# A change to a kernel

A Trainium2 kernel in raw Bass. Each change is traced through the code before it is run; then its result is given, and at the end why.

## The inputs

From the reference program:

~~~python
kernel_name = 'mk_vit_tower_d1_tok_img768_r4_8af5f6'
~~~

The reference program's inputs, by name, type and shape:

~~~text
x: float32 [32, 3, 96, 96]
L0_tok_proj_w: float32 [192, 768]
L0_tok_proj_b: float32 [192]
L0_attn_ww1: float32 [2304, 192]
L0_attn_ww2: float32 [192, 768]
L0_attn_bb2: float32 [192]
L0_attn_sx1: float32 []
L0_attn_zx1: float32 []
L0_attn_sw1: float32 []
L0_attn_zw1: float32 []
L0_attn_sq: float32 []
L0_attn_zq: float32 []
L0_attn_sk: float32 []
L0_attn_zk: float32 []
L0_attn_sa: float32 []
L0_attn_za: float32 []
L0_attn_sv: float32 []
L0_attn_zv: float32 []
L0_attn_sx2: float32 []
L0_attn_zx2: float32 []
L0_attn_sw2: float32 []
L0_attn_zw2: float32 []
L0_ffn_Wg: float32 [192, 4]
L0_ffn_bg: float32 [4]
L0_ffn_W1: float32 [4, 192, 768]
L0_ffn_b1: float32 [4, 768]
L0_ffn_W2: float32 [4, 768, 192]
L0_ffn_b2: float32 [4, 192]
~~~

## The kernel

This version passes the check below. Parts that the changes do not touch are left out, as marked.

~~~python
from contextlib import ExitStack
import concourse.bass as bass
from concourse import mybir
F32 = mybir.dt.float32
BF16 = mybir.dt.bfloat16
F16 = mybir.dt.float16
I16 = mybir.dt.int16
I32 = mybir.dt.int32
U32 = mybir.dt.uint32
ALU = mybir.AluOpType
ACT = mybir.ActivationFunctionType
AX = mybir.AxisListType
P = 128
ROUND = 1.5 * 2.0 ** 23
QMAX = 15.0
# ... lines 16 to 22 stand in the diff
    _, TT, KE, _ = patches_d.shape
    T = TT * P
    E = proj_w_d.shape[2]
    EC = E // 2
    TAIL = E - P
    NTOK = 36
    IMGS = T // NTOK
    PAIRS = IMGS // 2
    HEADS, DH = 12, 64
    INNER = HEADS * DH
    HB = INNER // P
    _, NEXP, HM = b1_d.shape
    HID = HM * P
    CH = 288
    CI = CH // NTOK
    CHUNKS = T // CH
    PPC = PAIRS // CHUNKS
    HT = HEADS * NTOK
    TRI = 3
    TR = TRI * NTOK
    TRIS = HEADS // TRI
    G3 = HEADS // (2 * TRI)
    SG = 2 * TRIS
# ... lines 46 to 52 stand in the diff
    ROW = IDX + 4
    HI, LO = 2 * E, 2 * E + 2 * P
    QG, VG = HB // 2, PPC
    with ExitStack() as ctx:
        def sb(name, shape, dt=F32):
            return ctx.enter_context(nc.sbuf_tensor(name, shape, dt))
        def sem(name):
            return ctx.enter_context(nc.semaphore(name))
        def psum(name, shape):
            return ctx.enter_context(nc.psum_tensor(name, shape, F32))
        lin_bank = [psum(f"lin_bank{i}", [P, 2, 512]) for i in range(2)]
        score_bank = psum("score_bank", [P, 512])
# ... lines 65 to 71 stand in the diff
        slotT_bank = [score_bank[:], probT_bank[:]]
        down_bank = [head_bank[:, 0], head_bank[:, 1]]
        count_bank = lin_bank[0][:, 1, 0:(TT + 1) * 4].rearrange("p (t e) -> p t e", e=4)
        gate_bank = lin_bank[1][:, 1, 0:TT * 4].rearrange("p (t e) -> p t e", e=4)
        patches = sb("patches", [P, TT, KE, P])
        proj_w = sb("proj_w", [P, KE, E])
        proj_b = sb("proj_b", [P, E])
        bb2 = sb("bb2", [P, E])
        quant = sb("quant", [P, 16])
        early = sb("early", [P, 6 * INNER])
        ww1 = early[0:EC].rearrange("p (c n) -> p c n", c=2)
        ww1q = sb("ww1q", [EC, 2, 3 * INNER], BF16)
        ww2 = sb("ww2", [P, HB, E])
        ww2q = sb("ww2q", [P, HB, E], BF16)
# ... lines 86 to 91 left out
        ident = sb("ident", [P, P])
        identb = sb("identb", [P, P], BF16)
        identh = sb("identh", [P, P], F16)
        before = sb("before", [P, P], BF16)
        ones = sb("ones", [P, P], BF16)
        row = sb("row", [P, TT, ROW])
        row16 = row[:].rearrange("p t n -> p (t n)").bitcast(F16).rearrange("p (t n) -> p t n", t=TT)
# ... lines 99 to 102 left out
        rstd = sb("rstd", [P, TT])
# ... lines 104 to 106 left out
        xint = sb("xint", [P, 2, E], I16)
        xq = sb("xq", [P, TT, E], BF16)
        xqT = sb("xqT", [EC, 2, IMGS, DH], BF16)
        qint = sb("qint", [P, G3, CI, TRI, NTOK], I16)
# ... lines 111 to 113 left out
        q_slots = q[:, :, 0:QROW].rearrange("p b (x s n) -> p b x s n", x=G3 * CI, n=NTOK)
# ... lines 115 to 119 left out
        mx = sb("mx", [P, 2, SG])
        den = sb("den", [P, 2, SG])
        rden = sb("rden", [P, 2, SG])
        dif = sb("dif", [P, 2, SG * NTOK])
        ex = sb("ex", [P, 2, SG * NTOK])
        aint = sb("aint", [P, 2, SG * NTOK], I16)
        aq = sb("aq", [P, 2, SG * NTOK], BF16)
        aT = sb("aT", [P, 2, HT], BF16)
# ... lines 128 to 135 stand in the diff
        tile_no = sb("tile_no", [P, SLOT_TILES])
        logit = sb("logit", [P, TT, NEXP])
        isbest = sb("isbest", [P, TT, NEXP])
        best = sb("best", [P, TT])
        onehot = sb("onehot", [P, TT + 1, NEXP], BF16)
        ntile = sb("ntile", [P, NEXP], I32)
        first = sb("first", [P, NEXP])
        prod = sb("prod", [P, NEXP, NEXP])
        place = sb("place", [P, TT, NEXP])
        slot = sb("slot", [P, TT], I32)
        slot_f = sb("slot_f", [P, TT])
        started = sb("started", [P, SLOT_TILES, NEXP])
        expert = sb("expert", [P, SLOT_TILES], I32)
        expert_f = sb("expert_f", [P, SLOT_TILES])
        region = sb("region", [P, NEXP], BF16)
        tile_row = sb("tile_row", [P, SLOT_TILES])
        start_of = sb("start_of", [P, SLOT_TILES, NEXP])
# ... lines 153 to 155 left out
        b1 = sb("b1", [P, NEXP, HM])
        b2 = sb("b2", [P, NEXP, E])
        w1 = sb("w1", [P, NEXP, 3, HID], F16)
        w2 = early[:].bitcast(F16).rearrange("p (e m s n) -> p e m s n", e=NEXP, s=2, m=HM)
        warm = sb("warm", [1, 1])
        flat = patches[:].rearrange("p t k n -> p (t k n)")
        w1f = flat[:, 0:NEXP * 2 * HID].rearrange("p (e c n) -> p e c n", e=NEXP, c=2)
        w2f = [proj_w[:], ww2[:]] + [flat[:, x * HM * E:(x + 1) * HM * E].rearrange("p (m n) -> p m n", m=HM) for x in range(2)]
# ... lines 164 to 175 left out
        yo = late[:, y0:y0 + YB * E].rearrange("p (b n) -> p b n", b=YB)
        hres = late[:, y0 + YB * E:y0 + (YB + 2) * E].rearrange("p (b n) -> p b n", b=2)
        g0 = y0 + (YB + 2) * E
        g = late[:, g0:g0 + 2 * HID].rearrange("p (b m n) -> p b m n", b=2, m=HM)
        slots_d = nc.dram_tensor("slots", (SLOTS, ROW), F32).ap()
        (quant_in, proj_in, bias_in, bb2_in, ww2_in, gate_in, b12_in, blank_out,
         scattered) = map(sem, (
             "quant_in", "proj_in", "bias_in", "bb2_in", "ww2_in", "gate_in", "b12_in",
             "blank_out", "scattered"))
        stored = [sem(f"stored{b}") for b in range(YB)]
        w1_in = [sem(f"w1_in{e}") for e in range(NEXP)]
        w2_in = [sem(f"w2_in{e}") for e in range(NEXP)]
        patch_in = [sem(f"patch_in{t}") for t in range(TT)]
        ww1_in = [sem(f"ww1_in{s}") for s in range(3)]
        xs_in = [sem(f"xs_in{j}") for j in range(SLOT_TILES)]
        pool_step, nought_ok, ident_ok, pad_ok, qpad_ok, blank_ok, const_ok, setup, scales_ok, psum_clear = map(sem, (
            "pool_step", "nought_ok", "ident_ok", "pad_ok", "qpad_ok", "blank_ok", "const_ok", "setup", "scales_ok", "psum_clear"))
        w_int, w_quant, emb_ps, h_ok, stat_ok, aggr_ok, var_ok, rstd_ok, rscale_ok, norm_ok, xq_ok = map(sem, (
            "w_int", "w_quant", "emb_ps", "h_ok", "stat_ok", "aggr_ok", "var_ok", "rstd_ok", "rscale_ok",
            "norm_ok", "xq_ok"))
        hb_ok, xqT_ps, xqT_ok = map(sem, ("hb_ok", "xqT_ps", "xqT_ok"))
        lin_ps, lin_int, q_ok, k_ok, v_ok = map(sem, ("lin_ps", "lin_int", "q_ok", "k_ok", "v_ok"))
# ... lines 198 to 205 stand in the diff
            "slotT_ps", "slotT_ok", "up_ps", "g_ok", "ghi_ok", "glo_ok", "down_ps", "res_ok", "y_ok"))
        STEPS = PAIRS - 1
        def lin_groups(i):
# ... lines 209 to 224 left out
        def tiles_at(i, delay):
            return [t for t in range(TT) if i - delay == 4 + min(2 * t, PAIRS - 2)]
        lin_no, lin_order = {}, []
        for i in [-1, -0.5] + list(range(STEPS)):
# ... lines 229 to 231 left out
        SPLITS = [(1, e, c) for e in range(NEXP) for c in range(2)] + [(2, e, c) for e in range(NEXP) for c in range(2)]
        EARLY = 2 * NEXP
# ... lines 234 to 259 left out
        def _(sp):
# ... lines 261 to 271 left out
            sp.dma_start(gate_w[:], gate_w_d).then_inc(gate_in, 16)
            sp.dma_start(gate_b[:], gate_b_d.partition_broadcast(P)).then_inc(gate_in, 16)
            for e in range(NEXP):
                sp.wait_ge(emb_ps, 2 * e + 2)
                sp.dma_start(w1f[:, e, 0], w1_d[0:P, e]).then_inc(w1_in[e], 16)
                for half in range(2):
                    sp.dma_start(w1f[half * TAIL:(half + 1) * TAIL, e, 1], w1_d[P:E, e]).then_inc(w1_in[e], 16)
# ... lines 279 to 282 left out
            for b in range(BLANKS):
                sp.dma_start(slots_d[b * tiles * P:(b + 1) * tiles * P, :].rearrange("(j p) n -> p j n", p=P),
                             blank[:].unsqueeze(1).to_broadcast([P, tiles, ROW])).then_inc(blank_out, 16)
            for e in range(NEXP):
# ... lines 287 to 303 left out
        def _(pool):
            gp = nc.gpsimd
# ... lines 306 to 310 left out
            gp.memset(nought[:], 0.0).then_inc(nought_ok, 1)
            step(gp.memset(ident[:], 0.0))
            step(gp.affine_select(out=ident[:], in_=ident[:], compare_op=ALU.not_equal, fill=1.0, base=0,
                                  pattern=[[-1, P]], channel_multiplier=1))
            gp.tensor_copy(identb[:], ident[:]).then_inc(ident_ok, 1)
            gp.tensor_copy(identh[:], ident[:]).then_inc(ident_ok, 1)
            gp.memset(nhalf[:], -0.5).then_inc(ident_ok, 1)
            pool.wait_ge(ident_ok, 3)
            step(gp.memset(blank[:, 0:IDX], 0.0))
            gp.iota(blank[:, IDX:ROW].bitcast(I32), pattern=[[0, 4]], base=T, channel_multiplier=1).then_inc(blank_ok, 1)
            gp.iota(row[:, :, IDX:ROW].bitcast(I32), pattern=[[P, TT], [0, 4]], base=0,
                    channel_multiplier=1).then_inc(blank_ok, 1)
            gp.memset(row[:, :, IDX - TAIL // 2:IDX], 0.0).then_inc(const_ok, 1)
            step(gp.memset(before[:], 1.0))
# ... lines 325 to 330 stand in the diff
                if e:
                    gp.memset(earlier[:, e, 0:e], 1.0).then_inc(const_ok, 1)
                gp.memset(earlier[:, e, e:], 0.0).then_inc(const_ok, 1)
            for j in range(SLOT_TILES):
                gp.memset(tile_no[:, j:j + 1], float(j)).then_inc(const_ok, 1)
                gp.memset(tile_row[:, j:j + 1], float(j * P - T)).then_inc(const_ok, 1)
            for e in range(NEXP):
                gp.memset(region[:, e:e + 1], float(e * TT)).then_inc(const_ok, 1)
            def add_bias(t):
# ... lines 340 to 342 left out
                gp.tensor_tensor(row[:, t, 0:E], row[:, t, 0:E], bb2[:], ALU.add).then_inc(hb_ok, 1)
            for t in range(TT):
                pool.wait_ge(var_ok, t + 1)
                gp.tensor_tensor(rstd[:, t:t + 1], veps[:, t:t + 1], nhalf[:], ALU.pow).then_inc(rstd_ok, 1)
# ... lines 347 to 349 left out
            def scale(t):
                pool.wait_ge(var_ok, TT + t + 1)
                gp.tensor_tensor(rstd[:, t:t + 1], veps[:, t:t + 1], nhalf[:], ALU.pow).then_inc(rstd_ok, 1)
            def scatter(w, t0, t1):
                if w == 0:
                    pool.wait_ge(blank_out, 16 * BLANKS)
                    pool.wait_ge(const_ok, NCONST)
                pool.wait_ge(xlo_ok, t1)
                pool.wait_ge(xhi_ok, 2 * t1)
                pool.wait_ge(slot_ok, w + 1)
                for t in range(t0, t1):
                    gp.indirect_dma_start(out=slots_d, out_offset=bass.IndirectOffsetOnAxis(ap=slot[:, t:t + 1], axis=0),
                                          in_=row[:, t, :], in_offset=None,
                                          bounds_check=SLOTS - 1, oob_is_err=False).then_inc(scattered, 16)
            for t in range(6):
# ... lines 365 to 374 stand in the diff
                pool.wait_ge(y_ok, j + 1)
                gp.indirect_dma_start(out=out_d, out_offset=bass.IndirectOffsetOnAxis(
                                          ap=xs(j)[:, IDX:IDX + 1].bitcast(I32), axis=0),
# ... lines 378 to 382 left out
        def _(act):
# ... lines 384 to 391 left out
            def tokens_T(c):
                act.wait_ge(xqT_ps, c + 1)
                off = c * CH % P
                a.copy(xqT[:, :, c * CI:(c + 1) * CI, 0:NTOK],
                       xqT_bank[:, :, off:off + CH].rearrange("p c (i n) -> p c i n", n=NTOK)).then_inc(xqT_ok, 1)
            def linear(x):
                kind, c, n = x
                j = lin_no[x]
                bank = lin_bank[j % 2]
# ... lines 401 to 415 left out
                a.activation(qint[:, :, :, n], bank[:, :, 0:CH].rearrange(
                                 "p g (i n) -> p g i n", n=NTOK), ACT.Copy, scale=rq).then_inc(lin_int, 1)
# ... lines 418 to 429 left out
            def output(p):
                act.wait_ge(o_ps, p + 1)
                if p == 0:
                    act.wait_ge(w_quant, len(WCH))
                if p >= 4 and p % 2 == 0:
                    act.wait_ge(o_ok, p // 2 - 1)
                dst = oint[:, p // 2 % 2, :, (p % 2) * 2 * NTOK:(p % 2 + 1) * 2 * NTOK]
                a.activation(dst.rearrange("p m (r n) -> p r m n", r=2),
                             head_bank[:, :, 0:HB * NTOK].rearrange("p r (m n) -> p r m n", m=HB),
                             ACT.Copy, scale=ro).then_inc(o_int, 1)
            def norm_high(t):
                act.wait_ge(xn_ok, t + 1)
                a.copy(row16[:, t, HI:HI + E], xn[:, t % 2]).then_inc(xhi_ok, 1)
                a.copy(row16[:, t, HI + E:HI + 2 * P], xn[:, t % 2, P:E]).then_inc(xhi_ok, 1)
            def probs_T(p):
                act.wait_ge(aT_ps, p + 1)
# ... lines 446 to 456 stand in the diff
            pads = xqT[:].rearrange("p c i n -> p (c i n)").bitcast(F32)
            a.copy(pads, nought[0:EC].to_broadcast([EC, pads.shape[1]])).then_inc(pad_ok, 1)
            act.wait_ge(scales_ok, 1)
# ... lines 460 to 473 left out
            for i in range(STEPS):
# ... lines 475 to 480 left out
                if 2 <= i < CHUNKS:
                    tokens_T(i)
                if i >= 2:
# ... lines 484 to 516 stand in the diff
            a.activation(warm[:], nhalf[0:1], ACT.Gelu)
            act.wait_ge(b12_in, 32)
            act.wait_ge(expert_ok, 1)
            experts = load_experts(mybir.EngineType.Activation)
            def slots_T(j):
# ... lines 522 to 525 left out
                a.copy(xT[:, j % 3], bank.rearrange("p (s n) -> p s n", s=4)).then_inc(slotT_ok, 1)
# ... lines 527 to 539 left out
        def _(dve):
# ... lines 541 to 546 left out
            def mul(out, x, y):
                step(d.tensor_tensor(out, x, y, ALU.mult))
            d.memset(probT_bank[:], 0.0).then_inc(psum_clear, 1)
# ... lines 550 to 552 left out
            step(d.tensor_scalar(zr[:], zero, ROUND, ROUND, ALU.add, ALU.subtract))
            step(d.tensor_scalar(lo[:], zr[:], -1.0, None, ALU.mult))
            step(d.tensor_scalar(hi[:], zr[:], -1.0, QMAX, ALU.mult, ALU.add))
# ... lines 556 to 563 left out
            d.tensor_tensor(so, scl[:, X2:X2 + 1], scl[:, W2Q:W2Q + 1], ALU.mult).then_inc(scales_ok, 1)
# ... lines 565 to 572 left out
            def moments(t, n):
                d.bn_stats(stats[:, n % 2], row[:, t, 0:E]).then_inc(stat_ok, 1)
# ... lines 575 to 577 left out
            def guard(t, n):
                dve.wait_ge(aggr_ok, n + 1)
                d.tensor_scalar(veps[:, t:t + 1], mv[:, t, 1:2], EPS, None, ALU.add).then_inc(var_ok, 1)
            def token_scale(t):
                dve.wait_ge(rstd_ok, t + 1)
                d.tensor_tensor(rscale[:, t:t + 1], rstd[:, t:t + 1], inv[:, X1:X1 + 1], ALU.mult).then_inc(rscale_ok, 1)
            def round_tokens(t):
                dve.wait_ge(rscale_ok, t + 1)
                d.tensor_scalar(xint[:, t % 2], row[:, t, 0:E], mv[:, t, 0:1], rscale[:, t:t + 1],
                                ALU.subtract, ALU.mult).then_inc(norm_ok, 1)
# ... lines 588 to 613 left out
            def split_low(n):
# ... lines 615 to 617 left out
                d.scalar_tensor_tensor(wlo[rows], w[rows], WSCALE, whi[rows], ALU.mult, ALU.subtract).then_inc(wlo_ok, 1)
            def row_max(i):
                dve.wait_ge(s_ps, i + 1)
                d.tensor_reduce(mx[0:TR, i % 2], groups(score_bank[0:TR, 0:SG * NTOK]), AX.X, ALU.max).then_inc(mx_ok, 1)
            def less_max(i):
# ... lines 623 to 625 left out
                d.tensor_tensor(groups(dif[0:TR, i % 2]), groups(score_bank[0:TR, 0:SG * NTOK]),
                                mx[0:TR, i % 2].unsqueeze(2).to_broadcast([TR, SG, NTOK]),
                                ALU.subtract).then_inc(dif_ok, 1)
            for t in range(TT):
# ... lines 630 to 635 left out
                d.tensor_tensor(row[:, t, 0:E], emb_bank[t][:, 0:E], proj_b[:], ALU.add).then_inc(h_ok, 1)
# ... lines 637 to 658 left out
            def each_expert(x, n):
                return x.unsqueeze(2).to_broadcast([P, n, NEXP])
            def each_tile(x, n):
                return x.unsqueeze(1).to_broadcast([P, n, NEXP])
            done = {}
            def routing(ins, name, w):
                routed[0] += 1
                done[name, w] = routed[0]
                ins.then_inc(route, 1)
# ... lines 668 to 680 stand in the diff
                routing(d.tensor_reduce(best[:, ts], logit[:, ts], AX.X, ALU.max), "best", w)
            def marked(w):
                ts, n = wave(w)
                dve.wait_ge(route, done["best", w])
                routing(d.tensor_tensor(isbest[:, ts], logit[:, ts], each_expert(best[:, ts], n), ALU.is_equal), "marked", w)
            def ranked(w):
                ts, n = wave(w)
                dve.wait_ge(route, done["marked", w])
                routing(d.tensor_tensor(logit[:, ts], isbest[:, ts], each_tile(prio[:], n), ALU.mult), "ranked", w)
            def best_rank(w):
                ts, n = wave(w)
                dve.wait_ge(route, done["ranked", w])
                routing(d.tensor_reduce(best[:, ts], logit[:, ts], AX.X, ALU.max), "best_rank", w)
            def picked(w):
                ts, n = wave(w)
                dve.wait_ge(route, done["best_rank", w])
                d.tensor_tensor(onehot[:, ts], logit[:, ts], each_expert(best[:, ts], n), ALU.is_equal).then_inc(onehot_ok, 1)
            def placed(w):
                ts, n = wave(w)
                dve.wait_ge(onehot_ok, w + 1)
                dve.wait_ge(count_ps, w + 1)
                routing(d.tensor_tensor(place[:, ts], count_bank[:, ts], onehot[:, ts], ALU.mult), "placed", w)
            def summed(w):
                ts, n = wave(w)
                dve.wait_ge(route, done["placed", w])
                routing(d.tensor_reduce(slot_f[:, ts], place[:, ts], AX.X, ALU.add), "summed", w)
            def slotted(w):
                ts, n = wave(w)
                dve.wait_ge(route, done["summed", w])
                d.tensor_copy(slot[:, ts], slot_f[:, ts]).then_inc(slot_ok, 1)
            def row_sum(p):
                dve.wait_ge(ex_ok, p + 1)
                d.tensor_reduce(den[0:TR, p % 2], groups(ex[0:TR, p % 2]), AX.X, ALU.add).then_inc(den_ok, 1)
# ... lines 714 to 716 left out
            def product(p):
                dve.wait_ge(rden_ok, p + 1)
                d.scalar_tensor_tensor(groups(aint[0:TR, p % 2]), groups(ex[0:TR, p % 2]), inv[0:TR, AQ:AQ + 1],
                                       rden[0:TR, p % 2].unsqueeze(2).to_broadcast([TR, SG, NTOK]),
                                       ALU.mult, ALU.mult).then_inc(aint_ok, 1)
            def clip_probs(p):
                dve.wait_ge(aint_ok, p + 1)
                if p >= 2:
                    dve.wait_ge(aT_ps, p - 1)
                clip(aq[0:TR, p % 2], aint[0:TR, p % 2], AQ, TR).then_inc(aq_ok, 1)
            def clip_outputs(n):
                dve.wait_ge(o_int, 2 * n + 2)
                clip(oT[:, :, n * 4 * NTOK:(n + 1) * 4 * NTOK], oint[:, n % 2], X2).then_inc(o_ok, 1)
            def project(t):
                dve.wait_ge(pr_ps, t + 1)
                dve.wait_ge(hb_ok, t + 1)
                d.scalar_tensor_tensor(row[:, t, 0:E], proj_bank[t], so, row[:, t, 0:E],
                                       ALU.mult, ALU.add).then_inc(h2_ok, 1)
            def row_moments(t):
                dve.wait_ge(h2_ok, t + 1)
                moments(t, TT + t)
# ... lines 738 to 744 stand in the diff
            def norm_low(t):
                dve.wait_ge(xhi_ok, 2 * t + 2)
                d.tensor_tensor(row16[:, t, LO:LO + E], xn[:, t % 2], row16[:, t, HI:HI + E],
                                ALU.subtract).then_inc(xlo_ok, 1)
            for i in range(STEPS):
                new, old = i >= 1, i >= 1
                p = i - 1
                for t in tiles_at(i, 1):
# ... lines 753 to 758 stand in the diff
                    less_max(i)
                if i == 1:
                    token_scale(TT - 1)
# ... lines 762 to 765 left out
                for t in tiles_at(i, 1):
                    project(t)
# ... lines 768 to 771 left out
                if i >= 4 and i % 2 == 0:
                    clip_outputs(i // 2 - 2)
                for x in values[:1]:
                    linear(x)
                for t in tiles_at(i, 1):
# ... lines 777 to 779 left out
                for x in values[1:]:
                    linear(x)
                for t in tiles_at(i, 2):
# ... lines 783 to 789 stand in the diff
                for t in tiles_at(i, 1):
                    variance(t, TT + t)
                for x in clipped:
                    if x[0] != "v":
                        linear(x)
                for t in tiles_at(i, 1):
                    guard(t, TT + t)
                if i < STEPS - 1:
                    for n in splits_at(i - 1):
                        if n < IN_STEPS:
                            split_low(n)
            row_max(15)
# ... lines 802 to 821 stand in the diff
            variance(5, TT + 5)
# ... lines 823 to 858 stand in the diff
            ranked(2)
            best_rank(2)
            picked(2)
# ... lines 862 to 864 left out
            rstep(d.tensor_scalar(ntile[:], count_bank[:, TT], 1.0 / P, (P - 1) / 2 / P, ALU.mult, ALU.add))
            rstep(d.tensor_tensor(prod[:], earlier[:], each_tile(ntile[:], NEXP), ALU.mult))
            rstep(d.tensor_reduce(first[:], prod[:], AX.X, ALU.add))
            rstep(d.tensor_tensor(started[:], each_expert(tile_no[:], SLOT_TILES), each_tile(first[:], SLOT_TILES),
                                  ALU.is_ge))
            rstep(d.tensor_reduce(expert_f[:], started[:], AX.X, ALU.add))
            rstep(d.tensor_tensor(start_of[:], started[:], each_tile(first[:], SLOT_TILES), ALU.mult))
            rstep(d.tensor_reduce(first_of[:], start_of[:], AX.X, ALU.max))
            rstep(d.scalar_tensor_tensor(at_row[:], expert_f[:], float(T), tile_row[:], ALU.mult, ALU.add))
            d.scalar_tensor_tensor(slot_row[:], first_of[:], -float(P), at_row[:], ALU.mult, ALU.add).then_inc(slot_row_ok, 1)
            d.tensor_scalar(expert[:], expert_f[:], -1.0, None, ALU.add).then_inc(expert_ok, 1)
# ... lines 876 to 880 left out
            def residual(j):
                d.tensor_tensor(hres[:, j % 2], xs(j)[:, 0:E],
                                b2[:, bass.ds(experts[j], 1), :].rearrange("p e n -> p (e n)"), ALU.add).then_inc(res_ok, 1)
            def finish(j):
# ... lines 885 to 888 left out
                d.scalar_tensor_tensor(yo[:, j % YB], down_bank[j % 2][:, 0:E], 1.0 / WSCALE, hres[:, j % 2],
                                       ALU.mult, ALU.add).then_inc(y_ok, 1)
# ... lines 891 to 896 left out
            def g_low(j, half):
                ms = slice(half * HM // 2, (half + 1) * HM // 2)
                dve.wait_ge(ghi_ok, 2 * j + half + 1)
                d.tensor_tensor(gs[:, j % 2, 1, ms], g[:, j % 2, ms], gs[:, j % 2, 0, ms],
                                ALU.subtract).then_inc(glo_ok, 1)
# ... lines 902 to 913 left out
        def _(pe):
            mm = nc.tensor.matmul
            def embed(t):
# ... lines 917 to 919 left out
                for kc in range(KE):
                    last = mm(emb_bank[t][:, 0:E], patches[:, t, kc], proj_w[:, kc], start=kc == 0, stop=kc == KE - 1)
                last.then_inc(emb_ps, 1)
            def tokens_T(c):
# ... lines 924 to 926 left out
                for x in range(3):
                    t = c * CH // P + x
                    for h in range(2):
                        last = nc.tensor.transpose(xqT_bank[:, h, x * P:(x + 1) * P], xq[:, t, h * EC:(h + 1) * EC], identb[:])
                last.then_inc(xqT_ps, 1)
            def linear(x, keep=False):
                kind, c, n = x
                j = lin_no[x]
                bank = lin_bank[j % 2]
                if j >= 2:
                    pe.wait_ge(lin_int, j - 1)
                if keep:
                    mm(bank[:, 0], ones[:], ww2q[:].rearrange("p m n -> p (m n)")[:, 0:512], start=True, stop=True)
# ... lines 940 to 942 left out
                for half in range(2):
                    for kc in range(2):
                        if kind == "v":
                            p, w0 = c * PPC + n, 2 * INNER + half * INNER // 2
                            last = mm(bank[:, half, 0:INNER // 2], xqT[:, kc, 2 * p:2 * p + 2, :].rearrange("p i n -> p (i n)"),
                                      ww1q[:, kc, w0:w0 + INNER // 2], start=kc == 0, stop=kc == 1)
                        else:
                            m = HB + 2 * n + half if kind == "k" else n + QG * half
                            last = mm(bank[:, half, 0:CH], ww1q[:, kc, m * P:(m + 1) * P],
                                      xqT[:, kc, c * CI:(c + 1) * CI, 0:NTOK], start=kc == 0, stop=kc == 1)
                last.then_inc(lin_ps, 1)
            def scores(p):
# ... lines 955 to 960 left out
                for par in range(2):
                    i = 2 * r + par
                    cols = slice(i * NTOK, (i + 1) * NTOK)
                    for g in range(G3):
                        for tri in range(2):
                            s0 = ((par * G3 + g) * 2 + tri) * NTOK
                            for x in range(2):
                                part = 2 * tri + x
                                q0 = (g * CI + i) * 4 * TR + part * TR
                                last = mm(score_bank[:, s0:s0 + NTOK], q[:, c % 2, q0:q0 + P],
                                          k[:, c % 2, TRI * g + tri + x, cols], start=x == 0, stop=x == 1)
                last.then_inc(s_ps, 1)
            def probs_T(p):
# ... lines 974 to 982 stand in the diff
                    for par in range(2):
                        sg = par * TRIS + n
                        last = nc.tensor.transpose(dst[64 * par:64 * par + NTOK, n * TR:(n + 1) * TR],
                                                   aq[0:TR, p % 2, sg * NTOK:(sg + 1) * NTOK], identb[0:TR, 0:TR])
                last.then_inc(aT_ps, 1)
            def attend(p):
                pe.wait_ge(aT_ok, p + 1)
                pe.wait_ge(v_ok, p + 1)
                if p == 0:
                    pe.wait_ge(h_ok, TT)
                if p >= 1:
                    pe.wait_ge(o_int, p)
                for m in range(HB):
                    for hp in range(2):
                        for par in range(2):
                            rows = slice(64 * par, 64 * par + NTOK)
                            h = 2 * m + hp
                            last = mm(head_bank[DH * hp:DH * hp + DH, par, m * NTOK:(m + 1) * NTOK],
                                      v[rows, p % VB, h * DH:(h + 1) * DH],
                                      aT[rows, p % 2, h * NTOK:(h + 1) * NTOK], start=True, stop=True)
                last.then_inc(o_ps, 1)
            def project(t):
                if 1 <= t < TT - 4:
                    pe.wait_ge(h2_ok, t)
                if t >= TT - 4:
                    pe.wait_ge(lin_int, len(lin_order))
                pe.wait_ge(dif_ok, min(5 + 2 * t, PAIRS))
                pe.wait_ge(o_ok, -(-(t + 1) * P // (4 * NTOK)))
                pe.wait_ge(w_quant, len(WCH))
                for m in range(HB):
# ... lines 1013 to 1035 stand in the diff
                t0, t1 = WAVES[w]
                end = t1 + (t1 == TT)
                pe.wait_ge(onehot_ok, w + 1)
                pe.wait_ge(const_ok, NCONST)
# ... lines 1040 to 1043 left out
                mm(bank[:, t0:end], before[:], onehot[:, t0:end], start=True, stop=False)
                for t in range(end - 1):
                    s = max(t0, t + 1)
                    mm(bank[:, s:end], ones[:], onehot[:, t:t + 1].to_broadcast([P, end - s, NEXP]), start=False, stop=False)
                mm(bank[:, t0:t1], ones[:],
                   region[:].unsqueeze(1).to_broadcast([P, t1 - t0, NEXP]), start=False, stop=True).then_inc(count_ps, 1)
# ... lines 1050 to 1064 left out
                    scores(0)
            for x in lin_groups(-0.5):
                linear(x)
            for i in range(STEPS):
                pe.wait_ge(dif_ok, i + 1)
# ... lines 1070 to 1075 stand in the diff
                for x in lin_groups(i)[:1]:
                    linear(x, KEEP_FROM <= i < KEEP_TO)
                if 2 <= i < CHUNKS:
                    pe.wait_ge(aT_ok, i - 1)
                    tokens_T(i)
                for t in tiles_at(i, 0):
                    if i < STEPS - 1:
                        project(t)
                if i >= 2:
# ... lines 1085 to 1120 stand in the diff
            count(2)
            def pieces(x):
                return [x[:, HI:HI + P], x[:, LO:LO + P], x[:, HI + P:HI + 2 * P], x[:, LO + P:LO + 2 * P]]
            def slots_T(j):
# ... lines 1125 to 1128 left out
                for s, x in enumerate(pieces(xs(j).bitcast(F16))):
                    last = nc.tensor.transpose(out[:, s], x, identh[:])
                last.then_inc(slotT_ps, 1)
# ... lines 1132 to 1141 left out
            def up(j, m):
# ... lines 1143 to 1145 left out
                for x, (part, piece) in enumerate(PASSES):
                    last = mm(up_bank[n % 4][:, 0:P], up_weights(j, part, m), xT[:, j % 3, piece],
                              start=x == 0, stop=x == len(PASSES) - 1)
                last.then_inc(up_ps, 1)
            def down(j, m, following):
# ... lines 1151 to 1155 left out
                mm(down_bank[j % 2][:, 0:E], gs[:, j % 2, 0, m], we[:, 0:E], start=m == 0, stop=False)
                mm(down_bank[j % 2][:, 0:E], gs[:, j % 2, 0, m], we[:, E:2 * E], start=False, stop=False)
# ... lines 1158 to 1161 left out
                elif j + 1 < SLOT_TILES:
                    down_address(j + 1, 0)
                last = mm(down_bank[j % 2][:, 0:E], gs[:, j % 2, 1, m], we[:, 0:E], start=False, stop=m == HM - 1)
                if m == HM - 1:
# ... lines 1166 to 1172 stand in the diff
                for x in range(m):
                    mm(lin_bank[0][:, 0], ones[:], ww2q[:].rearrange("p m n -> p (m n)")[:, 0:512], start=True, stop=True)
            slots_T(0)
            slots_T(1)
# ... lines 1177 to 1239 left out
~~~

## The check

Each version is built for the chip and then run in the instruction-level simulator with its race detector on. The run must end, and the outputs must be finite and agree with the reference within bounds. A version can fail by a data race, a semaphore race, a deadlock, NaN or inf, wrong values, a read of memory that it has not written, or a refusal by the build. The simulator fills memory that was never written with NaN and refuses most reads of bytes that still belong to an earlier tile. The race detector takes semaphore waits and drains, with what follows from them, as order. Queue order serves between TensorE's matmuls and transposes, except in the row-tile case below; on another engine it does not order a compute instruction's write after an earlier compute instruction's read, whatever the distance. It also counts as data races, when nothing orders them, two engines on one PSUM bank and 32-partition quadrant, reads included; two matmuls from different row tiles of one tiling mode into one bank and quadrant; and two Pool instructions in which different Q7 cores both read or both write the same 16 partitions, the cores being counted from each operand's start partition. A wait on an engine's compute instruction covers its earlier compute instructions. Most reads of SBUF or PSUM bytes last written under another tensor's name are refused, padding included.

## Change 1, to the kernel above

~~~diff
--- before.py
+++ after.py
@@ -16,7 +16,7 @@
 EPS = 1e-5
 WSCALE = 64.0
 YB = 4
-NCONST = 3 + 4 + 3 + 4 + 12 + 1 + 12 + 4
+NCONST = 3 + 4 + 3 + 4 + 12 + 1 + 12 + 4 + 1
 X1, W1Q, QQ, KQ, AQ, VQ, X2, W2Q = range(8)
 def vit_kernel(nc, patches_d, proj_w_d, proj_b_d, quant_d, ww1_d, ww2_d, bb2_d,
                gate_w_d, gate_b_d, w1_d, b1_d, w2_d, b2_d, out_d):
@@ -46,7 +46,7 @@
     SLOT_TILES = (T + NEXP * (P - 1)) // P
     SLOTS = (NEXP - 1) * T + SLOT_TILES * P
     BLANKS = 3
-    GATES_AT = 12
+    CENTRE_AT, GATES_AT = 5, 12
     KEEP_FROM, KEEP_TO = 2, 9
     WAVES = [(0, 5), (5, 7), (7, TT)]
     IDX = 2 * E + TAIL
@@ -65,7 +65,8 @@
         probT_bank = psum("probT_bank", [P, 512])
         head_bank = psum("head_bank", [P, 2, 512])
         proj_bank = [score_bank[:, SG * NTOK:SG * NTOK + E]] * (TT - 4) + [lin_bank[0][:, 0, 0:E], lin_bank[1][:, 0, 0:E], score_bank[:, 0:E], head_bank[:, 1, 0:E]]
-        xnT_bank = [probT_bank[:, 256:512]] * 4 + [lin_bank[1][:, 0, 0:256]] + [probT_bank[:, 256:512]] * (TT - 6) + [lin_bank[0][:, 0, 0:256]]
+        rowT_bank = [probT_bank[:, 256:512]] * 4 + [lin_bank[1][:, 0, 0:256], probT_bank[:, 256:512], head_bank[:, 0, 0:256], probT_bank[:, 256:512], lin_bank[0][:, 0, 0:256]]
+        centre_bank = score_bank[0:EC, SG * NTOK + E:SG * NTOK + E + 4]
         emb_bank = [head_bank[:, 0], head_bank[:, 1], score_bank[:]] * 2 + [head_bank[:, 0], head_bank[:, 1], head_bank[:, 0]]
         xqT_bank = probT_bank[0:EC].bitcast(BF16)[:, 0:2 * 3 * P].rearrange("p (c n) -> p c n", c=2)
         up_bank = [lin_bank[i // 2][:, i % 2] for i in range(4)]
@@ -128,8 +129,10 @@
         oint = sb("oint", [P, 2, HB, 4 * NTOK], I16)
         oT = sb("oT", [P, HB, T], BF16)
         xn = sb("xn", [P, 2, E])
-        xnT = sb("xnT", [EC, 3, 2, P])
+        rowT = sb("rowT", [EC, 3, 2, P])
         gate_w = sb("gate_w", [EC, 2, NEXP])
+        gate_c = sb("gate_c", [EC, 2, NEXP])
+        averager = sb("averager", [EC, EC])
         gate_b = sb("gate_b", [P, NEXP])
         prio = sb("prio", [P, NEXP])
         earlier = sb("earlier", [P, NEXP, NEXP])
@@ -198,8 +201,9 @@
         s_ps, mx_ok, dif_ok, ex_ok, den_ok, rden_ok, aint_ok, aq_ok = map(sem, (
             "s_ps", "mx_ok", "dif_ok", "ex_ok", "den_ok", "rden_ok", "aint_ok", "aq_ok"))
         aT_ps, aT_ok, o_ps, o_int, o_ok = map(sem, ("aT_ps", "aT_ok", "o_ps", "o_int", "o_ok"))
-        pr_ps, h2_ok, xn_ok, xhi_ok, xlo_ok, xnT_ps, xnT_ok, gate_ps = map(sem, (
-            "pr_ps", "h2_ok", "xn_ok", "xhi_ok", "xlo_ok", "xnT_ps", "xnT_ok", "gate_ps"))
+        pr_ps, h2_ok, xn_ok, xhi_ok, xlo_ok, rowT_ps, rowT_ok, gate_ps = map(sem, (
+            "pr_ps", "h2_ok", "xn_ok", "xhi_ok", "xlo_ok", "rowT_ps", "rowT_ok", "gate_ps"))
+        centre_ps, gate_c_ok, scaled_ok = map(sem, ("centre_ps", "gate_c_ok", "scaled_ok"))
         whi_ok, wlo_ok, route, onehot_ok, count_ps, logit_ok, slot_ok, slot_row_ok, expert_ok = map(sem, (
             "whi_ok", "wlo_ok", "route", "onehot_ok", "count_ps", "logit_ok", "slot_ok", "slot_row_ok", "expert_ok"))
         slotT_ps, slotT_ok, up_ps, g_ok, ghi_ok, glo_ok, down_ps, res_ok, y_ok = map(sem, (
@@ -325,6 +329,7 @@
             gp.affine_select(out=before[:], in_=before[:], compare_op=ALU.is_gt, fill=0.0, base=0,
                              pattern=[[1, P]], channel_multiplier=-1).then_inc(const_ok, 1)
             gp.memset(ones[:], 1.0).then_inc(const_ok, 1)
+            gp.memset(averager[:], 1.0 / E).then_inc(const_ok, 1)
             gp.memset(onehot[:, TT], 0.0).then_inc(const_ok, 1)
             for e in range(NEXP):
                 gp.memset(prio[:, e:e + 1], float(NEXP - e)).then_inc(const_ok, 1)
@@ -365,10 +370,10 @@
                 scale(t)
             scatter(0, 0, 1)
             scale(6)
-            scatter(0, 1, 2)
+            scatter(0, 1, 3)
             pool.wait_ge(var_ok, 2 * TT)
             gp.tensor_tensor(rstd[:, 7:TT], veps[:, 7:TT], nhalf[:].to_broadcast([P, 2]), ALU.pow).then_inc(rstd_ok, 2)
-            scatter(0, 2, 5)
+            scatter(0, 3, 5)
             scatter(1, 5, 7)
             scatter(2, 7, TT)
             for j in range(SLOT_TILES):
@@ -446,11 +451,11 @@
                 if p >= 2:
                     act.wait_ge(o_ps, p - 1)
                 a.copy(aT[:, p % 2], probT_bank[:, 0:HT // 2].bitcast(BF16)).then_inc(aT_ok, 1)
-            def norm_T(t):
-                act.wait_ge(xnT_ps, t + 1)
+            def row_T(t):
+                act.wait_ge(rowT_ps, t + 1)
                 if t >= 3:
                     act.wait_ge(gate_ps, t - 2)
-                a.copy(xnT[:, t % 3], xnT_bank[t][0:EC].rearrange("p (c n) -> p c n", c=2)).then_inc(xnT_ok, 1)
+                a.copy(rowT[:, t % 3], rowT_bank[t][0:EC].rearrange("p (c n) -> p c n", c=2)).then_inc(rowT_ok, 1)
             act.wait_ge(nought_ok, 1)
             blocks = q[:].rearrange("p b n -> p (b n)").bitcast(F32)
             a.copy(blocks, nought[:].to_broadcast([P, blocks.shape[1]])).then_inc(qpad_ok, 1)
@@ -484,33 +489,31 @@
                     output(i - 2)
                 for x in lin_groups(i)[1:]:
                     linear(x)
-                if i < STEPS - 1:
-                    for t in tiles_at(i, 2):
-                        norm_high(t)
+                for t in tiles_at(i, 3):
+                    norm_high(t)
                 if i >= 1:
                     probs_T(i - 1)
-                for t in tiles_at(i, 3):
-                    norm_T(t)
+                for t in tiles_at(i, 2):
+                    row_T(t)
                 for n in splits_at(i):
                     split_high(n)
             exponential(15)
             output(13)
-            norm_T(4)
             probs_T(14)
+            output(14)
             norm_high(4)
             probs_T(15)
-            output(14)
             output(15)
+            row_T(5)
+            row_T(6)
             norm_high(5)
             split_high(12)
+            norm_high(6)
+            row_T(7)
+            row_T(8)
             split_high(13)
-            norm_high(6)
-            norm_T(5)
-            norm_T(6)
             norm_high(7)
             norm_high(8)
-            norm_T(7)
-            norm_T(8)
             split_high(14)
             split_high(15)
             act.wait_ge(const_ok, 1)
@@ -668,13 +671,23 @@
             def wave(w):
                 t0, t1 = WAVES[w]
                 return slice(t0, t1), t1 - t0
+            def centre_gate():
+                dve.wait_ge(gate_in, 32)
+                dve.wait_ge(centre_ps, 1)
+                d.tensor_tensor(gate_c[:], gate_w[:], centre_bank.unsqueeze(1).to_broadcast([EC, 2, NEXP]),
+                                ALU.subtract).then_inc(gate_c_ok, 1)
+            def scaled(w):
+                ts, n = wave(w)
+                dve.wait_ge(gate_ps, ts.stop)
+                dve.wait_ge(rstd_ok, TT + ts.stop)
+                d.tensor_tensor(logit[:, ts], gate_bank[:, ts], each_expert(rstd[:, ts], n), ALU.mult).then_inc(scaled_ok, 1)
             def biased(w):
                 ts, n = wave(w)
                 if w == 0:
                     dve.wait_ge(gate_in, 32)
                     dve.wait_ge(const_ok, NCONST)
-                dve.wait_ge(gate_ps, ts.stop)
-                d.tensor_tensor(logit[:, ts], gate_bank[:, ts], each_tile(gate_b[:], n), ALU.add).then_inc(logit_ok, 1)
+                dve.wait_ge(scaled_ok, w + 1)
+                d.tensor_tensor(logit[:, ts], logit[:, ts], each_tile(gate_b[:], n), ALU.add).then_inc(logit_ok, 1)
             def best_of(w):
                 ts, n = wave(w)
                 dve.wait_ge(logit_ok, w + 1)
@@ -738,7 +751,6 @@
             def norm(t):
                 dve.wait_ge(rstd_ok, TT + t + 1)
                 if t >= 2:
-                    dve.wait_ge(xnT_ps, t - 1)
                     dve.wait_ge(xlo_ok, t - 1)
                 d.tensor_scalar(xn[:, t % 2], row[:, t, 0:E], mv[:, t, 0:1], rstd[:, t:t + 1],
                                 ALU.subtract, ALU.mult).then_inc(xn_ok, 1)
@@ -753,6 +765,8 @@
                     dve.wait_ge(pr_ps, t + 1)
                 if new:
                     row_max(i)
+                if i == CENTRE_AT + 1:
+                    centre_gate()
                 if old:
                     row_sum(p)
                 if new:
@@ -783,7 +797,7 @@
                     norm(t)
                 if i == STEPS - 1:
                     clip_probs(p)
-                for t in tiles_at(i, 3):
+                for t in tiles_at(i, 4):
                     norm_low(t)
                 if old and i < STEPS - 1:
                     clip_probs(p)
@@ -802,20 +816,20 @@
             row_sum(14)
             less_max(15)
             inverse(14)
+            scaled(0)
             product(14)
+            biased(0)
             clip_probs(14)
+            best_of(0)
             row_sum(15)
+            marked(0)
             inverse(15)
+            ranked(0)
             product(15)
+            best_rank(0)
+            clip_probs(15)
+            picked(0)
             clip_outputs(6)
-            clip_probs(15)
-            norm_low(4)
-            biased(0)
-            best_of(0)
-            marked(0)
-            ranked(0)
-            best_rank(0)
-            picked(0)
             project(5)
             row_moments(5)
             placed(0)
@@ -823,36 +837,39 @@
             summed(0)
             guard(5, TT + 5)
             slotted(0)
-            clip_outputs(7)
-            norm(5)
             project(6)
             row_moments(6)
-            norm_low(5)
+            norm_low(4)
             variance(6, TT + 6)
+            clip_outputs(7)
             guard(6, TT + 6)
+            norm(5)
             project(7)
             row_moments(7)
+            norm(6)
             variance(7, TT + 7)
-            norm(6)
             project(8)
             row_moments(8)
-            norm_low(6)
+            norm_low(5)
             variance(8, TT + 8)
             dve.wait_ge(aggr_ok, 2 * TT)
             d.tensor_scalar(veps[:, 7:TT], mv[:, 7:TT, 1], EPS, None, ALU.add).then_inc(var_ok, 2)
-            norm(7)
-            norm(8)
+            norm_low(6)
+            scaled(1)
             biased(1)
             best_of(1)
             marked(1)
             ranked(1)
+            norm(7)
             best_rank(1)
+            norm(8)
             picked(1)
-            norm_low(7)
-            norm_low(8)
             placed(1)
             summed(1)
             slotted(1)
+            norm_low(7)
+            norm_low(8)
+            scaled(2)
             biased(2)
             best_of(2)
             marked(2)
@@ -974,9 +991,9 @@
                 pe.wait_ge(aq_ok, p + 1)
                 if p >= 1:
                     pe.wait_ge(aT_ok, p)
-                for t in tiles_at(p, 3):
-                    if p < STEPS:
-                        pe.wait_ge(xnT_ok, t + 1)
+                for t in tiles_at(p, 2):
+                    if t < 4:
+                        pe.wait_ge(rowT_ok, t + 1)
                 pe.wait_ge(xqT_ok, min(max(2, p + 2), CHUNKS))
                 dst = probT_bank[:, 0:HT // 2].bitcast(BF16)
                 for n in range(TRIS):
@@ -1013,23 +1030,31 @@
                     last = mm(proj_bank[t], oT[:, m, t * P:(t + 1) * P], ww2q[:, m], start=m == 0,
                               stop=m == HB - 1)
                 last.then_inc(pr_ps, 1)
-            def norm_T(t):
-                if 1 <= t < TT - 1:
-                    pe.wait_ge(xnT_ok, t)
-                pe.wait_ge(xn_ok, t + 1)
+            def row_T(t):
+                if 1 <= t < TT - 1 and t != 6:
+                    pe.wait_ge(rowT_ok, t)
+                pe.wait_ge(h2_ok, t + 1)
+                if t == 6:
+                    pe.wait_ge(o_int, PAIRS)
                 for c in range(2):
-                    last = nc.tensor.transpose(xnT_bank[t][0:EC, c * P:(c + 1) * P],
-                                               xn[:, t % 2, c * EC:(c + 1) * EC], ident[:])
-                last.then_inc(xnT_ps, 1)
+                    last = nc.tensor.transpose(rowT_bank[t][0:EC, c * P:(c + 1) * P],
+                                               row[:, t, c * EC:(c + 1) * EC], ident[:])
+                last.then_inc(rowT_ps, 1)
+            def centre_gate():
+                pe.wait_ge(gate_in, 32)
+                pe.wait_ge(const_ok, NCONST)
+                for c in range(2):
+                    last = mm(centre_bank, averager[:], gate_w[:, c], start=c == 0, stop=c == 1)
+                last.then_inc(centre_ps, 1)
             def gate(t):
-                pe.wait_ge(xnT_ok, t + 1)
-                pe.wait_ge(gate_in, 32)
+                pe.wait_ge(rowT_ok, t + 1)
+                pe.wait_ge(gate_c_ok, 1)
                 pe.wait_ge(lin_int, len(lin_order))
                 for w, (t0, t1) in enumerate(WAVES):
                     if w and t0 <= t < t1:
-                        pe.wait_ge(logit_ok, w)
+                        pe.wait_ge(scaled_ok, w)
                 for c in range(2):
-                    last = mm(gate_bank[:, t], xnT[:, t % 3, c], gate_w[:, c],
+                    last = mm(gate_bank[:, t], rowT[:, t % 3, c], gate_c[:, c],
                               start=c == 0, stop=c == 1)
                 last.then_inc(gate_ps, 1)
             def count(w):
@@ -1070,6 +1095,8 @@
                 for t in tiles_at(i, 1):
                     pe.wait_ge(h2_ok, t + 1)
                 scores(i + 1)
+                if i == CENTRE_AT:
+                    centre_gate()
                 if i == KEEP_FROM:
                     pe.wait_ge(w_quant, len(WCH))
                     pe.wait_ge(const_ok, NCONST)
@@ -1085,36 +1112,35 @@
                     attend(i - 2)
                 for x in lin_groups(i)[1:]:
                     linear(x, KEEP_FROM <= i < KEEP_TO)
-                for t in tiles_at(i, 3):
+                if i == GATES_AT:
+                    for t in range((GATES_AT - 6) // 2):
+                        gate(t)
+                for t in tiles_at(i, 2):
                     pe.wait_ge(aT_ok, i - 1)
-                    norm_T(t)
+                    row_T(t)
                 if i >= 1:
                     probs_T(i - 1)
-                for t in tiles_at(i, 4):
-                    if i > GATES_AT:
-                        gate(t)
-                if i == GATES_AT:
-                    for t in range((GATES_AT - 8) // 2 + 1):
+                if i > GATES_AT:
+                    for t in tiles_at(i, 3):
                         gate(t)
             attend(13)
-            norm_T(4)
+            project(5)
+            gate(4)
             probs_T(14)
-            gate(4)
+            attend(14)
             probs_T(15)
-            attend(14)
-            project(5)
+            pe.wait_ge(rowT_ok, 5)
+            project(6)
             attend(15)
             count(0)
-            project(6)
+            row_T(5)
+            row_T(6)
             project(7)
             project(8)
-            pe.wait_ge(aT_ok, PAIRS)
-            norm_T(5)
-            norm_T(6)
             gate(5)
             gate(6)
-            norm_T(7)
-            norm_T(8)
+            row_T(7)
+            row_T(8)
             count(1)
             gate(7)
             gate(8)
@@ -1166,7 +1192,7 @@
                     last.then_inc(down_ps, 1)
             pe.wait_ge(expert_ok, 1)
             experts = load_experts(mybir.EngineType.PE)
-            pe.wait_ge(xnT_ok, TT)
+            pe.wait_ge(rowT_ok, TT)
             pe.wait_ge(h2_ok, TT)
             for n, m in enumerate([2, 2, 2, 2, 2, 2]):
                 pe.wait_ge(wlo_ok, IN_STEPS + n + 1)
~~~

### Trace

1. The diff in order.
- NCONST gains 1. CENTRE_AT = 5 is added.
- xnT_bank becomes rowT_bank; tile 5 stays in probT_bank, tile 6 moves to head_bank[:, 0]. centre_bank is score_bank[0:96, 480:484].
- xnT becomes rowT; gate_c and averager are new. The semaphores centre_ps, gate_c_ok and scaled_ok are new.
- Pool: memset of averager; scatter(0,1,2) and (0,2,5) become (0,1,3) and (0,3,5).
- ACT: norm_high at delay 3, row_T at delay 2, new tail order.
- DVE: centre_gate, scaled, biased in place; norm drops its xnT_ps wait; norm_low at delay 4; new tail.
- PE: transposes read row after h2_ok; centre_gate; gate uses gate_c; probs_T waits, loop and tail are reordered.

2. Sizes. E = 192, EC = 96, TT = 9, T = 1152, PAIRS = 16, STEPS = 15, CHUNKS = 4, SG*NTOK = 288. centre_bank ends at column 484, inside the 512 of one bank and clear of scores (0:288) and proj_bank (288:480). New SBUF is 384 + 32 bytes per partition; the total cannot be formed from what is printed.

3. Arithmetic. Is scaling after the matmul the same function? (row - mean)·rstd·W equals rstd·row·(W - column mean of W), since mean times the column sum is row times the column mean. averager holds 1/192 and two K = 96 passes sum all 192 rows, so each of the 96 output partitions holds the column mean. `scaled` multiplies by rstd, `biased` adds gate_b. The values agree up to fp32 rounding.

4. First writers. averager: Pool memset, covered by `pe.wait_ge(const_ok, NCONST)`, one increment for the extra 1. gate_w: gate_in 32 on both sides. gate_c: DVE before `pe.wait_ge(gate_c_ok, 1)`. logit: scaled before biased, with scaled_ok w+1. Operands are legal: one PSUM input for each DVE op, fp32 SBUF inputs for PE.

5. centre_gate on score_bank. PE at i = 5 waits dif_ok 6 and h2_ok 1, so the less_max(5) and project(0) reads are over. It issues scores(6), which takes s_ps to 7, then the two centre matmuls. Groups in that bank are complete, so clearing has_written costs nothing. The DVE read at i = 6 waits centre_ps 1, and scores(7) waits dif_ok 7, issued after that read.

6. Can row_max(6) meet the centre matmuls? It waits only s_ps 7 and reads the same bank and quadrants, while the PE write follows that increment. The PSUM page of the Trainium skill counts disjoint columns of one bank and quadrant as a collision. At i = 6 the pr_ps wait is absent, since tiles_at(6,1) is empty. What can order it is DVE's own iteration 5: its `linear(x)` calls need results of linear groups, and PE issues `lin_groups(5)` after centre_gate. A wait on such a group covers the earlier centre matmuls. The definition of values/clipped and DVE's linear are left out, so whether iteration 5 takes groups of 5 or of 4 is unprinted. The other DVE work (clip_probs(i - 1) beside PE's probs_T(i - 1)) is aligned by iteration, and keep-warm linears span 2 to 8, so groups at 5 are likely. This stays the open risk.

7. probT_bank in the loop. row_T(0) is at i = 6, row_T(3) at i = 12. PE waits aT_ok i-1 first, so the previous aT copy is done. It then transposes and runs probs_T(i-1). ACT runs probs_T(i-1) before row_T(t), so its rowT copy follows that PE write. The next PE write is probs_T(p = i), where tiles_at(p, 2) gives the same t and rowT_ok t+1 is waited. Closed.

8. rowT slots. ACT row_T(3) waits gate_ps 1; gates 0, 1, 2 are issued at i = 12 before PE row_T(3). gate(3) is at 13. row_T(4) at 14 waits gate_ps 2; row_T(8) waits gate_ps 6, met by gate(5). Each slot is free in time and none of these waits is circular.

9. xn without the xnT_ps wait. Its readers are now norm_high and norm_low. norm(t) waits xlo_ok t-1, and norm_low(t-2) waited xhi_ok. norm(4) at i = 14 needs xlo_ok 3; norm_low(2) ran at i = 12. Both readers are covered.

10. PE tail banks. project(5) uses lin_bank[0] half 0 after all lin_int. project(6) uses lin_bank[1] half 0, read by ACT row_T(4), and `pe.wait_ge(rowT_ok, 5)` closes it. row_T(5) writes probT_bank after attend(15) waited aT_ok 16. row_T(6) writes head_bank[:, 0] after o_int 16, which also covers project(8) in head_bank[:, 1]. row_T(7) waits rowT_ok 7. row_T(8) writes lin_bank[0] half 0 after h2_ok 9, hence after the DVE project(5) read.

11. gate_bank. gate(5) waits scaled_ok 1 and gate(7) waits scaled_ok 2, so the DVE reads end before PE rewrites the bank. Moving the wait from logit_ok is sound because biased no longer reads PSUM.

12. Tail progress. scaled(0) needs gate_ps 5: PE does attend(13), project(5) (o_ok 6 from clip_outputs(5) at i = 14), then gate(4), with no later DVE work needed. clip_probs(14) frees probs_T(14), attend(14), then output(14) and norm_high(4). project(6) needs o_ok 7 from clip_outputs(6), which needs only o_int 14. project(7) needs o_ok 8 from clip_outputs(7), issued before DVE project(7), with o_int 16 from output(15). norm(6) needs scale(6), behind scatter(0,0,1), whose slot_ok 1 comes earlier on DVE.

13. After the first wave. scaled(1) needs gate_ps 7, issued before row_T(7). norm(7) needs the paired pow after scatter(0,1,3), whose xlo_ok 3 is old. picked(1) follows norm(8), and count(1) waits it without a cycle. norm_high(7) stands behind split_high(12) and (13), whose waits are left out.

14. Row contents. norm_high and norm_low write half-words from 2E, that is fp32 column 192 on; row_T reads columns 0 to 191. Nothing overlaps.

15. Weighing. The arithmetic, slots, waits and tail orders close. The riskiest new access is row_max(6) beside the centre matmuls in score_bank. No printed line closes it; the DVE linear waits of iteration 5 probably do. A pass is forecast, with a PSUM bank race as the alternative.

Verdict before the run: it passes the check (chance of passing: 62 in 100).

### Result

The version failed with a data race.

~~~text
PsumBankConflict: PSUM bank conflict (core 0): DVE READ(score_bank) and the earlier PE WRITE(score_bank) both use PSUM bank 4, partitions 0-31, and nothing orders them: the earlier instruction is PE instruction #401 and engine DVE is only synchronized with PE instructions through #399.
Prior Instruction I-2889 :  PE Matmult out=[dt.float32@score_bank_set+480:[[512, 96], [1, 4]]] in=[dt.float32@gate_w_set+4:[[8, 96], [1, 4]], dt.float32@averager_set:[[96, 96], [1, 96]]] start_tensor_calc=False stop_tensor_calc=True tile_size=(128, 128) tile_position=(0, 0)  update:S[centre_ps]++1
Current Instruction I-1699 : DVE TensorReduce wait:S[s_ps]>=7 out=[dt.float32@mx_set:[[16, 108], [1, 8]]] in=[dt.float32@score_bank_set:[[512, 108], [36, 8], [1, 36]]] op=AluOpType.max axis=AxisListType.X  update:S[mx_ok]++1
~~~

## Trying a fix

Step 6 found it: PE #401 is the second centre matmul, writing column 480; `row_max(6)`, waiting only for s_ps 7, is covered through #399, the end of `scores(6)`. Issuing the centre pair before `scores(6)` makes that existing wait cover both matmuls.

~~~diff
--- before.py
+++ after.py
@@ -1095,7 +1095,7 @@
                 for t in tiles_at(i, 1):
                     pe.wait_ge(h2_ok, t + 1)
-                scores(i + 1)
                 if i == CENTRE_AT:
                     centre_gate()
+                scores(i + 1)
                 if i == KEEP_FROM:
                     pe.wait_ge(w_quant, len(WCH))
~~~

The dif_ok 6 and h2_ok 1 waits still precede the centre writes, and s_ps 7 now follows them. `scores(6)` clears only written-bits, not columns 480 to 483, and the DVE read precedes `less_max(6)`, whose dif_ok 7 holds `scores(7)`. The gate_in and const_ok waits now stand before `scores(6)`, but const_ok was already awaited at step 2. The main risk is a later race in the reordered tail, hidden until now. Chance of passing: 84 in 100.

The patched version passed the check.

The run confirms the order, and the two early waits of the moved call caused no deadlock; it was simulated, not run on a chip. The patch cures the fault, and no later race in the tail appeared. `scores(6)` now stands behind the centre matmuls and their gate_in wait. Mending DVE instead, with `centre_gate()` before `row_max(i)`, would also serve; no run tested that.

## Why change 1 failed

The deciding rule is the check's bank rule, which the PSUM page of the Trainium skill also states: two engines may not use one bank and quadrant at once. Before the change, the loop's writes to score_bank beside those of `scores`, which are those of `project(t)`, were held by DVE's `pr_ps` wait ahead of `row_max(i)`. A chip could be harmed too: the page reports an error and wrong data for colliding reads. Whether the two overlap in time was not run.

The trace in hindsight. Step 6 found the exact pair and the right rule, then let it go with "so groups at 5 are likely". It assumed that DVE's iteration 5 waits on a linear group that PE issues after `centre_gate()`, and inferred this from the alignment of other work. The message refutes it. The printed lines gave the direct edge, `dve.wait_ge(s_ps, i + 1)`, and put `row_max(i)` ahead of DVE's `centre_gate()`, where the wait on `centre_ps` stands. With no printed line ordering the pair, the open risk should have become the forecast.

Step 5 is correct about the earlier readers and about `scores(7)`, and the patched version still rests on that, but these do not cover `row_max(6)`. Step 15 repeated that no printed line closes the risk and, on the same false guess about iteration 5, still forecast a pass.

To carry over. When a change adds a matmul into spare columns of a PSUM bank that another engine reads or writes in the same quadrants, check that each such access is ordered, by its own wait or through earlier ones, after an increment on the new matmul or on a later compute instruction or drain of TensorE, or that the new matmul is ordered after that access in the same way. A wait on the matmul just before it covers nothing later, and disjoint columns do not help.
